# A change to a kernel

A Trainium2 kernel in Tile. Each change is traced through the code before it is run; then its result is given, and at the end why.

## The inputs

From the reference program:

~~~python
kernel_name = 'mk_decoder_postln_d1_seqx_r4_4fc5f6'
~~~

The reference program's inputs, by name, type and shape:

~~~text
x: float32 [2, 512, 1024]
ctx_4096: float32 [2, 1024, 1024]
L0_attn_wq: float32 [4096, 1024]
L0_attn_wk: float32 [1024, 1024]
L0_attn_wv: float32 [1024, 1024]
L0_attn_wo: float32 [1024, 4096]
L0_xattn_x1_scale: float32 [1]
L0_xattn_x1_zp: float32 [1]
L0_xattn_x2_scale: float32 [1]
L0_xattn_x2_zp: float32 [1]
L0_ffn_w_gate: float32 [2752, 1024]
L0_ffn_w_up: float32 [2752, 1024]
L0_ffn_w_down: float32 [1024, 2752]
~~~

## The kernel

This version passes the check below. Parts that the changes do not touch are left out, as marked.

~~~python
from contextlib import ExitStack
import concourse.bass as bass
import concourse.tile as tile
from concourse import mybir
from concourse.bass import ts
from concourse.masks import make_identity
from concourse._compat import with_exitstack
F32 = mybir.dt.float32
BF16 = mybir.dt.bfloat16
I32 = mybir.dt.int32
F32R = mybir.dt.float32r
AF = mybir.ActivationFunctionType
ALU = mybir.AluOpType
AX = mybir.AxisListType
PSUM = bass.MemoryType.PSUM
P = 128
B = 2
N = 512
NT = B * N
D = 1024
KC = D // P
NTT = NT // P
TPB = N // P
NQ = 32
NKV = 8
G = NQ // NKV
M = 1024
INTER = 2752
NCHUNK = INTER // P
REST = INTER - NCHUNK * P
HALF = 512
BLOCK = P // G
KH = KC // 2
NH = N // 2
Q4 = D // 4
LN_EPS = 1e-5
QSCALE = P ** -0.5
# ... lines 38 to 43 stand in the diff
    r0 = pool.tile([P, 1], F32, tag="ln_r0", name="ln_r0")
    nc.vector.reciprocal(r0, sd)
    c = pool.tile([P, 1], F32, tag="ln_c", name="ln_c")
    nc.vector.scalar_tensor_tensor(c, r0, r0, ve, ALU.mult, ALU.mult)
    nc.vector.tensor_scalar(c, c, -0.5, 1.5, ALU.mult, ALU.add)
    r = pool.tile([P, 1], F32, tag="ln_r", name="ln_r")
    nc.vector.tensor_tensor(r, r0, c, ALU.mult)
    return r
def layer_norm(nc, pool, x):
    stats = pool.tile([P, 2, 6], F32, tag="ln_stats", name="ln_stats")
    for h in range(2):
        nc.vector.bn_stats(stats[:, h, :], x[:, ts(h, HALF)])
# ... lines 56 to 60 left out
    nc.vector.tensor_scalar(x, x, mv[:, 0:1], r, ALU.subtract, ALU.mult)
def strassen_right(nc, pool, x, name):
    b11, b12, b21, b22 = (x[:, ts(k, KH), ts(n, NH)] for k in range(2) for n in range(2))
    t = pool.tile([P, 4, KH, NH], F32, tag="t", name=name)
    t1, t2, t3, t4 = (t[:, k] for k in range(4))
# ... lines 66 to 70 left out
def strassen_left(nc, tc, pool, w, name):
    a11, a12, a21, a22 = (w[:, h, ts(k, KH)] for h in range(2) for k in range(2))
    s = pool.tile([P, 3, KH, P], F32, tag="s", name=name)
    s1, s2, s4 = (s[:, k] for k in range(3))
# ... lines 75 to 79 left out
def strassen(nc, spaces, work, left, right, outs, name):
    c11, c12, c21, c22 = outs
    def like(y):
        return y if len(c11.shape) == 2 else y.rearrange("p (k c) -> p k c", c=c11.shape[2])
    def product(ps, k, start):
        for c in range(KH):
            nc.tensor.matmul(ps, left[k - 1][:, c, :], right[k - 1][:, c, :],
                             start=start and c == 0, stop=c == KH - 1, skip_group_check=True)
    def bank(k):
        return spaces[k // 2].tile([P, NH], F32, tag="p", name=f"prod{k}_{name}")
    p1, u2, u3 = (work.tile([P, NH], F32, tag=f"st{k}", name=f"st{k}_{name}", bufs=1) for k in range(3))
    one, two = bank(0), bank(1)
    product(one, 1, True)
    nc.scalar.copy(p1, one)
    yield
    product(two, 6, True)
    nc.vector.tensor_tensor(u2, two, p1, ALU.add)
    yield
    roomy = spaces[0] is not spaces[1]
    if roomy:
        three = bank(2)
        product(three, 5, True)
        yield
    product(one, 2, False)
    nc.scalar.copy(c11, like(one))
    yield
    product(two, 7, False)
    nc.vector.tensor_tensor(u3, two, p1, ALU.add)
    yield
    if roomy:
        nc.vector.tensor_tensor(c22, like(three), like(u3), ALU.add)
        four = bank(3)
        product(four, 4, True)
        nc.vector.tensor_tensor(c21, like(four), like(u3), ALU.add)
        yield
    else:
        three = bank(2)
        product(three, 5, True)
        nc.vector.tensor_tensor(c22, like(three), like(u3), ALU.add)
        yield
        product(two, 4, False)
        nc.vector.tensor_tensor(c21, like(two), like(p1), ALU.add)
        yield
    product(three, 3, False)
    nc.vector.tensor_tensor(c12, like(three), like(u2), ALU.add)
    yield
class Background:
    def __init__(self):
        self.queue = []
    def add(self, steps, share=1):
        self.queue.append([steps, share, 0])
    def step(self):
        while self.queue:
            item = self.queue[0]
# ... lines 134 to 136 left out
            try:
                next(item[0])
                return
            except StopIteration:
                self.queue.pop(0)
    def drain(self):
        while self.queue:
            for _ in self.queue.pop(0)[0]:
                pass
def attention(nc, tc, consts, xbuf, tpool, wpool, ps_p, ps_y, dram, kept, complete, between):
    ident, mask_i, keep_cur = consts
    xT_d, wq_d, wk_d, wv_d = dram
    with ExitStack() as ctx:
        qpool = ctx.enter_context(tc.tile_pool(name="a_q", bufs=2))
        kvpool = ctx.enter_context(tc.tile_pool(name="a_kv", bufs=2))
# ... lines 152 to 158 stand in the diff
        order = [(b, g, j) for b, g in groups for j in range(PAIRS)]
        weights, lefts, right = {}, {}, {}
        def load_weight(n):
            if n >= len(order):
                return
            _, g, j = order[n]
            w = wpool.tile([P, 2, KC, P], F32, tag="w", name=f"w_{n}")
            for h in range(2):
                src = (wv_d if h else wk_d)[g] if j == 0 else wq_d[g * G + 2 * (j - 1) + h]
                nc.sync.dma_start(out=w[:, h], in_=src)
            weights[n] = w
        def prepare(n):
            if n < len(order):
                lefts[n] = strassen_left(nc, tc, wpool, weights[n], f"s_{n}")
        def load_x(b):
            xT = xbuf.tile([P, KC, N], F32, tag=f"x{b}", name=f"xT{b}")
            for c in range(KC):
                if b == 0 and c in (0, 1, 3, 5):
                    these = slice(c, c + (1 if c == 0 else 3 if c == 5 else 2))
                    for h, src in enumerate((wk_d, wv_d)):
                        nc.sync.dma_start(out=weights[0][:, h, these], in_=src[0][:, these])
                queue = nc.scalar if b == 0 else nc.sync
# ... lines 181 to 183 left out
        weights[0] = wpool.tile([P, 2, KC, P], F32, tag="w", name="w_0")
        x0 = load_x(0)
        load_weight(1)
        qT, kT, vT, v, vd = {}, {}, {}, {}, {}
# ... lines 188 to 201 left out
        def project(n):
            b, g, j = order[n]
            if j == 0:
                c1 = kT[b, g] = kvpool.tile([P, N], F32, tag="kT", name=f"kT_{n}")
                c2 = vT[b, g] = kvpool.tile([P, N], F32, tag="vT", name=f"vT_{n}", bufs=1)
            else:
                if j == 1:
                    qT[b, g] = qpool.tile([P, N // BLOCK, G, BLOCK], F32, tag="qT", name=f"qT_{b}_{g}")
# ... lines 210 to 214 left out
            outs = [c[:, ts(half, c.shape[1] // 2)] for c in (c1, c2) for half in range(2)]
            for k, _ in enumerate(strassen(nc, (ps_p, ps_y if b == 0 else ps_p), work, lefts.pop(n), right[b], outs, n)):
                if k == 4:
                    prepare(n + 1)
                elif k == 6:
                    load_weight(n + 2)
                yield
        def transpose_v(b, g):
            ps = ps_t.tile([P, TPB, P], F32, tag="t", name=f"vtr_{b}_{g}")
            for i in range(TPB):
                nc.tensor.transpose(ps[:, i, :], vT[b, g][:, ts(i, P)], ident)
            v[b, g] = kvpool.tile([P, TPB, P], F32, tag="v", name=f"v_{b}_{g}")
            nc.scalar.copy(v[b, g], ps)
            vd[b, g] = kvpool.tile([P, TPB - 1, P], F32, tag="vd", name=f"vd_{b}_{g}")
            nc.vector.tensor_tensor(vd[b, g], v[b, g][:, 1:], v[b, g][:, : TPB - 1], ALU.subtract)
        def pieces(m):
            b, g = groups[m]
            for j in range(PAIRS):
                yield from project(m * PAIRS + j)
# ... lines 234 to 263 stand in the diff
            total = work.tile([P, G], F32, tag="total", name=f"total_{b}_{g}_{i}")
            for h in range(G):
                nc.scalar.activation(
                    s[:, h, :], s[:, h, :], AF.Exp, bias=top[:, h : h + 1], scale=QSCALE,
                    accum_out=total[:, h : h + 1],
                )
            inv = work.tile([P, G], F32, tag="inv", name=f"inv_{b}_{g}_{i}")
            nc.vector.reciprocal(inv, total)
            nc.vector.tensor_tensor(s, s, inv.unsqueeze(2).to_broadcast([P, G, P]), ALU.mult)
            return s
        def transpose_p(b, g, i, s):
            ps = ps_t.tile([P, G, P], F32, tag="t", name=f"pt_{b}_{g}_{i}")
            for c in range(G):
                nc.tensor.transpose(ps[:, :, ts(c, BLOCK)], s[:, c, :], ident)
            cur = work.tile([P, G, P], F32, tag="cur", name=f"cur_{b}_{g}_{i}", bufs=1)
            if i == 0:
                nc.vector.tensor_copy(cur, ps)
                return cur, None
            both = work.tile([P, G, P], F32, tag="both", name=f"both_{b}_{g}_{i}", bufs=1)
# ... lines 283 to 289 stand in the diff
                return
# ... lines 291 to 324 stand in the diff
        for m, (b, g) in enumerate(groups):
            if m + 1 == NKV:
                x1 = load_x(1)
# ... lines 328 to 359 stand in the diff
        load(n)
    yield
    x = respool.tile([P, TPB, D], F32, tag="xres", name=f"xres{b}")
# ... lines 363 to 412 stand in the diff
        self.ident, self.ident_bf, self.ones_bf = consts
        self.sc_d = sc_d
        self.a2, self.base = {}, {}
    def constants(self):
        nc, sc_d, one = self.nc, self.sc_d, self.pools[0]
        self.par = par = one.tile([P, 4], F32, tag="par", name="par")
        for k in range(4):
            nc.sync.dma_start(out=par[:, k : k + 1], in_=sc_d[k].partition_broadcast(P))
        self.inv = inv = one.tile([P, 4], F32, tag="inv", name="inv")
        self.tc.keep_in_program_order(nc.vector.reciprocal(inv[:, 0:1], par[:, 0:1]))
        nc.vector.reciprocal(inv[:, 2:3], par[:, 2:3])
        self.s12 = one.tile([P, 1], F32, tag="s12", name="s12")
        nc.vector.tensor_tensor(self.s12, par[:, 0:1], par[:, 2:3], ALU.mult)
        self.c12 = c12 = one.tile([P, 2], F32, tag="c12", name="c12")
        for k in range(2):
            nc.vector.tensor_scalar(c12[:, k : k + 1], par[:, 2 * k + 1 : 2 * k + 2], -1.0, QMID, ALU.mult, ALU.add)
        self.kcc = one.tile([P, 1], F32, tag="kcc", name="kcc")
        nc.vector.scalar_tensor_tensor(self.kcc, c12[:, 0:1], float(M), c12[:, 1:2], ALU.mult, ALU.mult)
        self.down = one.tile([P, 1], F32, tag="down", name="down")
        self.tc.keep_in_program_order(nc.vector.memset(self.down, -(RND + QMID)))
# ... lines 433 to 441 left out
    def whole(self, out, tmp, total=None):
        return self.nc.scalar.activation(out, tmp, AF.Identity, bias=self.down, accum_out=total)
    def context(self, b):
        nc = self.nc
        one, raw, work, ps_p = self.pools
# ... lines 447 to 449 left out
        for c in range(KC):
            r = raw.tile([P, D], F32, tag="raw", name=f"raw_{b}_{c}")
            nc.sync.dma_start(out=r, in_=self.ctx_d[b, ts(c, P), :])
            a = one.tile([P, D], BF16, tag=f"a2_{c}", name=f"a2_{b}_{c}")
            self.quantise(r, 1, r)
            yield
            self.tc.keep_in_program_order(self.whole(a, r))
            a2.append(a)
            yield
        base = self.base[b] = one.tile([P, D], F32, tag="base", name=f"base_{b}")
        for e in range(2):
            pairs = raw.tile([P, KC // 2, HALF], BF16, tag="raw", name=f"pairs_{b}_{e}")
            for c in range(KC // 2):
                first, second = (a2[2 * c + k][:, ts(e, HALF)] for k in range(2))
                add = nc.vector.tensor_tensor(pairs[:, c], first, second, ALU.add)
                if c == 0:
                    self.tc.keep_in_program_order(add)
            ps = ps_p.tile([P, HALF], F32, tag="p", name=f"cs_{b}_{e}")
            for c in range(KC // 2):
                nc.tensor.matmul(ps, self.ones_bf, pairs[:, c], start=c == 0, stop=c == KC // 2 - 1)
            nc.vector.tensor_scalar(base[:, ts(e, HALF)], ps, self.c12[:, 0:1], self.kcc, ALU.mult, ALU.add)
        yield
# ... lines 472 to 479 stand in the diff
            layer_norm(nc, work, x)
            tmp = raw.tile([P, D], F32, tag="raw", name=f"tmp_{t}")
            a1 = work.tile([P, D], BF16, tag="a1", name=f"a1_{t}", bufs=1)
            rows = work.tile([P, 1], F32, tag="rows", name=f"rows_{t}")
            self.quantise(x, 0, tmp)
            self.whole(a1, tmp, rows)
            nc.vector.tensor_tensor(rows, rows, self.c12[:, 1:2], ALU.mult)
            yield
            a1T = work.tile([P, KC, P], BF16, tag="a1T", name=f"a1T_{t}", bufs=1)
            ps = ps_p.tile([P, KC, P], BF16, tag="p", name=f"q_{t}")
            for c in range(KC):
                nc.tensor.transpose(ps[:, c, :], a1[:, ts(c, P)], self.ident_bf)
            nc.scalar.copy(a1T, ps)
            yield
            for e in range(2):
                half = ts(e, HALF)
                ps = ps_p.tile([P, HALF], F32, tag="p", name=f"m_{t}_{e}")
                for c in range(KC):
                    nc.tensor.matmul(ps, a1T[:, c, :], a2[c][:, half], start=c == 0, stop=c == KC - 1)
# ... lines 499 to 501 left out
            yield
            for e in range(2):
                ps = ps_p.tile([P, KC // 2, P], F32, tag="p", name=f"x2_{t}_{e}")
                for c in range(KC // 2):
                    nc.tensor.transpose(ps[:, c, :], x[:, ts(e * (KC // 2) + c, P)], self.ident)
                nc.scalar.copy(x2T[:, ts(e, KC // 2), ts(i, P)], ps)
            if t in self.spill:
                nc.sync.dma_start(out=self.spill[t], in_=x)
            yield
def load_factors(nc, pool, gate_up, m, name):
    wgu_d, rest_d, sums = gate_up
    w = pool.tile([P, 4, KH, P], F32, tag="w", name=f"wgu_{name}")
    if m == NCHUNK:
        rest = w[:, 0:2].rearrange("p a c i -> p (a c) i")
        nc.sync.dma_start(out=rest, in_=rest_d)
        return rest
    s = pool.tile([P, 3, KH, P], F32, tag="s", name=f"sgu_{name}")
    nc.sync.dma_start(out=w[:, 0:2], in_=wgu_d[m, :, 0].rearrange("p (j c) i -> p j c i", j=2))
    nc.sync.dma_start(out=s, in_=sums[m][:, 0:3])
# ... lines 521 to 535 stand in the diff
        units = [(b, m) for b in range(B) for m in range(PER)]
        held_from = len(units) - HELD
        acc, raw, halves, acts = {}, {}, {}, {}
        def load_unit(u):
            if u < len(units) and u not in left:
                left[u] = load_factors(nc, wpool, gate_up, units[u][1], u)
        def load_down(u):
            m = units[u][1]
            w = raw[u] = wdp.tile([P, D], F32, tag="wd", name=f"wd_{u}", bufs=1)
            rows = P if m < NCHUNK else REST
            if rows < P:
                nc.gpsimd.memset(w[rows:], 0.0)
            nc.sync.dma_start(out=w[:rows], in_=wd_d[m * P : m * P + rows, :])
        def split(u):
            slot = (u - PER) % 8 if u >= PER else 0
            if slot in (3, 4):
                if slot == 3:
                    room_x.append(xbuf.tile([P, 4, D], F32R, tag="x0", name=f"halves_{u}"))
                hi, lo = (room_x[-1][:, 2 * (slot - 3) + k] for k in range(2))
            else:
                places = [(wdp, "hi"), (wdp, "lo")]
                if slot == 5:
                    places = [(one_pool, "base"), (raw_pool, "raw")]
                elif slot > 5:
                    places = [(stream, "right")] * 2
                hi, lo = (pool.tile([P, D], F32R, tag=tag, name=f"{name}_{u}")
                          for name, (pool, tag) in zip(("hi", "lo"), places))
            nc.scalar.copy(hi, raw[u])
            nc.vector.tensor_tensor(lo, raw[u], hi.bitcast(F32), ALU.subtract)
            halves[u] = (hi, lo)
        def activate(u, g, up):
            if u < PER:
                act = acts[u] = inter.tile([P, N], F32R, tag="act", name=f"act_{u}")
            else:
                act = acts[u] = one_pool.tile([P, N], F32R, tag=f"a2_{(u - PER) % 8}", name=f"act_{u}")
            a = work.tile([P, N], F32, tag="a", name=f"sg_{u}")
# ... lines 572 to 575 left out
            a = work.tile([P, N], F32, tag="a", name=f"mag_{u}")
            r = work.tile([P, N], F32, tag="r", name=f"rnd_{u}", bufs=1)
            nc.scalar.activation(a, g, AF.Abs)
            nc.scalar.activation(g, g, AF.Sign)
            nc.vector.tensor_scalar(r, a, RND, RND, ALU.add, ALU.subtract)
            nc.vector.tensor_tensor(a, r, a, ALU.is_gt)
            nc.vector.tensor_tensor(r, r, a, ALU.subtract)
            nc.vector.tensor_tensor(act, r, g, ALU.mult)
        def gate_up_tiles(u):
            return [work.tile([P, N], F32, tag=tag, name=f"{tag}_{u}") for tag in ("g", "u")]
        def rest_unit(u, b):
# ... lines 587 to 593 stand in the diff
            nc.scalar.copy(up[:REST], ps[REST:])
            activate(u, g, up)
        def down_parts(ps, us, i, e, start, stop):
            parts = [(acts[v], half) for v in us for half in halves[v]]
            for k, (act, half) in enumerate(parts):
                nc.tensor.matmul(ps, act[:, ts(i, P)], half[:, ts(e, HALF)],
                                 start=start and k == 0, stop=stop and k == len(parts) - 1)
        def down(us, i, e):
            b, m = units[us[0]]
            t = b * TPB + i
            ps = ps_d.tile([P, HALF], F32, tag="d", name=f"d_{us[0]}_{i}_{e}")
            down_parts(ps, us, i, e, True, True)
            if m == 0:
                if e == 0:
                    acc[t] = accp.tile([P, D], F32, tag=f"acc{i}", name=f"acc{t}")
                nc.vector.tensor_copy(acc[t][:, ts(e, HALF)], ps)
            else:
                nc.vector.tensor_tensor(acc[t][:, ts(e, HALF)], ps, acc[t][:, ts(e, HALF)], ALU.add)
            if us[-1] % PER == NCHUNK and e == 1:
                x = stream.tile([P, 2, HALF], F32, tag="right", name=f"fin_x_{t}").rearrange("p a b -> p (a b)")
                nc.sync.dma_start(out=x, in_=spill[t])
                ends.append((t, x))
        def whole_numbers(r, m, a, sign, sums):
            for k, y in enumerate(sums):
                part = ts(k, y.shape[-1])
# ... lines 619 to 624 left out
        def finish(t, x, sums=None):
            if sums is None:
                sums = [acc[t]]
                a = wdp.tile([P, D], F32, tag="wd", name=f"fin_{t}", bufs=1)
                rm = raw_pool.tile([P, 2, D], BF16, tag="raw", name=f"fin_r_{t}")
# ... lines 630 to 648 left out
        def room(t):
            w = wpool.tile([P, 2 * D], F32, tag="w", name=f"fin_{t}")
            rm = w[:, D:].bitcast(BF16).rearrange("p (k d) -> p k d", k=2)
            return w[:, :D], rm, wpool.tile([P, D], BF16, tag="s", name=f"fin_s_{t}")
        def finish_last(t, x, sums):
            a, rm, sign = room(t)
            stats = work.tile([P, 2, 6], F32, tag="stats", name="stats", bufs=1)
            for k, y in enumerate(sums):
                part = ts(k, HALF)
# ... lines 658 to 663 left out
            ve = work.tile([P, 1], F32, tag="ve", name=f"ve_{t}")
            nc.vector.tensor_scalar(ve, mv[:, 1:2], LN_EPS, None, ALU.add)
            rs = inverse_root(nc, work, ve)
            shift = work.tile([P, 1], F32, tag="shift", name=f"shift_{t}")
            nc.vector.scalar_tensor_tensor(shift, mv[:, 0:1], -1.0, rs, ALU.mult, ALU.mult)
            one, two = x[:, :HALF], x[:, HALF:]
            nc.scalar.activation(one, one, AF.Identity, bias=shift, scale=rs)
            nc.vector.tensor_scalar(two, two, mv[:, 0:1], rs, ALU.subtract, ALU.mult)
            nc.scalar.dma_start(out=out[ts(t, P), :HALF], in_=one)
            nc.sync.dma_start(out=out[ts(t, P), HALF:], in_=two)
        todo, since, ends, room_x = [], [], [], []
        for u, (b, m) in enumerate(units):
            load_down(u)
            load_unit(u + 1)
            if m == NCHUNK:
                if b == 0:
                    finish_between()
                    right[1] = strassen_right(nc, tpool, x2T[1], "t2_1")
                rest_unit(u, b)
# ... lines 683 to 689 stand in the diff
                        todo = []
                    between(k)
                    if k in (2, 5) and ends:
                        norm(*finish(*ends.pop(0)))
                activate(u, g, up)
            split(u)
            since.append(u)
            if u < held_from and (len(since) == (4 if b else 2) or u + 1 == held_from):
                assert not todo
                todo = [(since, i, e) for i in range(TPB) for e in range(2)]
# ... lines 700 to 703 left out
        for i in range(TPB):
            t, ps = TPB + i, []
            for e in range(2):
                pool, tag = (ps_d, "d") if i % 2 == 0 else (ps_p, "p")
                ps.append(pool.tile([P, HALF], F32, tag=tag, name=f"d_last_{i}_{e}"))
                nc.tensor.matmul(ps[e], ident, acc[t][:, ts(e, HALF)], start=True, stop=False)
# ... lines 710 to 715 left out
            if i < TPB - 1:
                ended.append(finish(t, xres[t], ps))
            if i:
                norm(*ended.pop(0))
        finish_last(t, xres[t], ps)
@with_exitstack
# ... lines 722 to 749 stand in the diff
    tpool = ctx.enter_context(tc.tile_pool(name="tpool", bufs=1))
    scratch = ctx.enter_context(tc.tile_pool(name="scratch", bufs=1, space=bass.MemoryType.DRAM))
    pools = (
        ctx.enter_context(tc.tile_pool(name="b_one", bufs=1)),
        ctx.enter_context(tc.tile_pool(name="b_raw", bufs=1)),
        ctx.enter_context(tc.tile_pool(name="b_work", bufs=2)),
# ... lines 756 to 786 stand in the diff
            nc.vector.tensor_tensor(b12, b22, b12, ALU.subtract)
# ... lines 788 to 810 stand in the diff
            nc.vector.tensor_tensor(a21, a11, a21, ALU.subtract)
# ... lines 812 to 833 stand in the diff
        for u in range(2):
            if u not in left:
# ... lines 836 to 852 stand in the diff
        behind.drain()
# ... lines 854 to 860 stand in the diff
    from concourse.bass_utils import run_bass_kernel_spmd
    a = {k: np.asarray(v) for k, v in inputs.items()}
    x = a["x"].reshape(NT, D)
    def heads(w, n):
        return w.reshape(n, P, KC, P).transpose(0, 3, 2, 1)
    gu = np.stack([a["L0_ffn_w_gate"], a["L0_ffn_w_up"]]).reshape(2, INTER, KC, P)
    wgu = gu[:, : NCHUNK * P].reshape(2, NCHUNK, P, KC, P).transpose(1, 4, 0, 3, 2)
    wgu_rest = gu[:, NCHUNK * P :].reshape(2 * REST, KC, P).transpose(2, 1, 0)
    wd = a["L0_ffn_w_down"].T
    arrays = {
        "x": x,
        "xT": x.T,
        "ctx": a["ctx_4096"],
        "wq": heads(a["L0_attn_wq"], NQ),
        "wk": heads(a["L0_attn_wk"], NKV),
        "wv": heads(a["L0_attn_wv"], NKV),
        "wo": a["L0_attn_wo"].T.reshape(NKV, 2, 2, P, 2, HALF).transpose(1, 4, 3, 0, 2, 5).reshape(4, P, NKV, 2, HALF),
        "s1": a["L0_xattn_x1_scale"],
# ... lines 879 to 896 left out
~~~

## The check

Each version is built for the chip and then run in the instruction-level simulator with its race detector on. The run must end, and the outputs must be finite and agree with the reference within bounds. A version can fail by a data race, a semaphore race, a deadlock, NaN or inf, wrong values, a read of memory that it has not written, or a refusal by the build. The simulator fills memory that was never written with NaN and refuses most reads of bytes that still belong to an earlier tile. Tile gives a tile its slot at its first write; tiles of one tag take their slots in the order in which the code first writes them, while other ready work may be reordered; a deadlock over slots is found when the kernel is built.

## Change 1, to the kernel above

~~~diff
--- before.py
+++ after.py
@@ -38,6 +38,8 @@
 RND = 8388608.0
 QMID = 128.0
 MASKED = -3.0e38
+HQ = HALF // 2
+SLOT = {1: 0, 2: 1, 3: 6, 4: 3, 5: 4, 6: 5, 7: 2}
 def inverse_root(nc, pool, ve):
     sd = pool.tile([P, 1], F32, tag="ln_sd", name="ln_sd")
     nc.scalar.activation(sd, ve, AF.Sqrt)
@@ -152,7 +154,7 @@
         work = ctx.enter_context(tc.tile_pool(name="a_work", bufs=2))
         ps_s = ctx.enter_context(tc.tile_pool(name="ps_s", bufs=1, space=PSUM))
         ps_t = ctx.enter_context(tc.tile_pool(name="ps_t", bufs=1, space=PSUM))
-        ps_o = ctx.enter_context(tc.tile_pool(name="ps_o", bufs=1, space=PSUM))
+        factors = ctx.enter_context(tc.tile_pool(name="a_factors", bufs=1)).tile([P, 7, 7, P], F32, tag="factors", name="factors")
         groups = [(b, g) for b in range(B) for g in range(NKV)]
         STEPS = 6
         PAIRS = 1 + G // 2
@@ -234,30 +236,33 @@
                 if j == 0:
                     transpose_v(b, g)
                     yield
-        def scores(b, g, i):
+        def scores(b, g, i, meanwhile):
             s = work.tile([P, G, P], F32, tag="s", name=f"s_{b}_{g}_{i}")
-            ps = ps_s.tile([P, G, 2 * P // BLOCK, BLOCK], F32, tag="s", name=f"ps_{b}_{g}_{i}")
-            for c in range(G):
-                at = i * P + c * BLOCK
-                cut = max(P - at, 0)
-                nc.tensor.matmul(
-                    ps[:, c, cut // BLOCK : G + 1].rearrange("p d w -> p (d w)"),
-                    qT[b, g][:, G * i + c].rearrange("p h w -> p (h w)"),
-                    kT[b, g][:, at - P + cut : at + BLOCK], start=True, stop=True,
-                )
-            blocks = s.rearrange("p c (k w) -> p (c k) w", w=BLOCK)
-            mixed = blocks[:, 0:16:5]
             if i == 0:
                 nc.gpsimd.memset(s, MASKED)
-            else:
-                nc.scalar.copy(mixed, ps[:, :, 0])
-            for d in range(1, G):
-                if i:
-                    nc.scalar.copy(blocks[:, d:16:5][:, : G - d], ps[:, : G - d, d])
-                nc.scalar.copy(blocks[:, 16 - 4 * d : 16 : 5][:, :d], ps[:, G - d :, d])
-            nc.vector.copy_predicated(
-                mixed, mask_i.unsqueeze(1).to_broadcast([P, G, BLOCK]), ps[:, :, G]
-            )
+            for pair in range(G // 2):
+                ps = ps_s.tile([P, 2, 2 * P // BLOCK, BLOCK], F32, tag="s", name=f"ps_{b}_{g}_{i}_{pair}")
+                for k in range(2):
+                    c = 2 * pair + k
+                    at = i * P + c * BLOCK
+                    cut = max(P - at, 0)
+                    nc.tensor.matmul(
+                        ps[:, k, cut // BLOCK : G + 1].rearrange("p d w -> p (d w)"),
+                        qT[b, g][:, G * i + c].rearrange("p h w -> p (h w)"),
+                        kT[b, g][:, at - P + cut : at + BLOCK], start=True, stop=True,
+                    )
+                for k in range(2):
+                    c = 2 * pair + k
+                    if i:
+                        nc.scalar.copy(s[:, c, c * BLOCK :], ps[:, k, : G - c].rearrange("p d w -> p (d w)"))
+                    if c:
+                        nc.scalar.copy(s[:, c, : c * BLOCK], ps[:, k, G - c : G].rearrange("p d w -> p (d w)"))
+                mixed = s.rearrange("p c (k w) -> p (c k) w", w=BLOCK)[:, 10 * pair : 10 * pair + 6 : 5]
+                nc.vector.copy_predicated(
+                    mixed, mask_i.unsqueeze(1).to_broadcast([P, 2, BLOCK]), ps[:, :, G]
+                )
+                if pair == 0:
+                    meanwhile()
             top = work.tile([P, G], F32, tag="top", name=f"top_{b}_{g}_{i}")
             nc.vector.tensor_reduce(top, s, AX.X, ALU.max)
             nc.vector.tensor_scalar(top, top, -QSCALE, None, ALU.mult)
@@ -283,7 +288,6 @@
             nc.vector.tensor_tensor(cur, ps, keep_cur.unsqueeze(1).to_broadcast([P, G, P]), ALU.mult)
             nc.scalar.copy(both, ps)
             return cur, both
-        outputs = {}
         def weigh(pending, meanwhile):
             if pending is None:
                 meanwhile()
@@ -291,34 +295,31 @@
             b, g, i, s = pending
             cur, both = transpose_p(b, g, i, s)
             meanwhile()
-            ps = ps_o.tile([P, G, P], F32, tag="o", name=f"o_{b}_{g}_{i}")
+            ps = ps_t.tile([P, G, P], F32, tag="t", name=f"o_{b}_{g}_{i}")
             if i == 0:
                 nc.tensor.matmul(ps, v[b, g][:, 0, :], cur, start=True, stop=True)
             else:
                 nc.tensor.matmul(ps, v[b, g][:, i - 1, :], both, start=True, stop=False)
                 nc.tensor.matmul(ps, vd[b, g][:, i - 1, :], cur, start=False, stop=True)
             half, place = divmod(i, 2)
-            if place == 0:
-                outputs[b, g, half] = work.tile([P, 2, 2, NH], F32, tag=f"oT{half}", name=f"oT_{b}_{g}_{half}", bufs=2 - half)
-            nc.scalar.copy(outputs[b, g, half][:, :, :, ts(place, P)], ps.rearrange("p (k j) t -> p k j t", k=2))
-            if i == TPB - 1:
-                keep(b, g)
-                if g == NKV - 1:
-                    complete.add(b)
-        def keep(b, g):
-            a11, a12, a21, a22 = (outputs[b, g, h][:, k] for h in range(2) for k in range(2))
-            t = work.tile([P, 3, 2, NH], F32, tag="oS", name=f"oS_{b}_{g}", bufs=1)
-            s4, s1, s2 = (t[:, k] for k in range(3))
-            nc.vector.tensor_tensor(s1, a21, a22, ALU.add)
+            nc.scalar.copy(factors[:, 2 * half : 2 * half + 2, 2 * place : 2 * place + 2],
+                           ps.rearrange("p (k j) t -> p k j t", k=2))
+            if place:
+                keep(b, g, half)
+            if i == TPB - 1 and g == NKV - 1:
+                complete.add(b)
+        def left_sums(a11, a12, a21, a22, s1, s2, s4):
+            tc.keep_in_program_order(nc.vector.tensor_tensor(s1, a21, a22, ALU.add))
             nc.vector.tensor_tensor(s2, s1, a11, ALU.subtract)
             nc.vector.tensor_tensor(a21, a11, a21, ALU.subtract)
             nc.vector.tensor_tensor(s4, a12, s2, ALU.subtract)
-            to = kept[b]
-            nc.sync.dma_start(out=to[:, 0:2, g], in_=outputs[b, g, 0])
-            nc.sync.dma_start(out=to[:, 3, g], in_=a22)
-            nc.sync.dma_start(out=to[:, 4:6, g], in_=t[:, 1:3])
-            nc.sync.dma_start(out=to[:, 6, g], in_=a21)
-            nc.sync.dma_start(out=to[:, 2, g], in_=s4)
+        def keep(b, g, half):
+            own = slice(2 * half, 2 * half + 2)
+            left_sums(*(factors[:, own, k] for k in range(7)))
+            if half:
+                left_sums(*(factors[:, k] for k in range(7)))
+            for k in (3, 4, 5, 2, 6) if half else (0, 1):
+                nc.sync.dma_start(out=kept[b][:, g, k], in_=factors[:, k])
         for _ in pieces(0):
             pass
         pending = None
@@ -328,32 +329,50 @@
                 right[1] = strassen_right(nc, tpool, x1, "t_1")
             rest = pieces(m + 1) if m + 1 < len(groups) else iter(())
             for i in range(TPB):
-                s = scores(b, g, i)
-                weigh(pending, lambda: next(rest, None) or between(b, g, i))
-                pending = b, g, i, s
-                for _ in range(STEPS - 1):
+                def other():
                     next(rest, None)
                     between(b, g, i)
+                s = scores(b, g, i, other)
+                weigh(pending, other)
+                pending = b, g, i, s
+                for _ in range(STEPS - 2):
+                    other()
             for _ in rest:
                 pass
         weigh(pending, lambda: between(B - 1, NKV - 1, TPB))
-def project_out(nc, b, xres, spaces, psum, kept, complete, wo_d, sums, x_d):
+def project_out(nc, tc, b, xres, spaces, psum, kept, complete, wo_d, sums, x_d, gap):
     respool, stream, work = spaces
     LAST = NKV - 1
-    steps = [(q, k, s) for q in range(2) for k in (1, 6, 2, 7, 5, 4, 3) for s in range(LAST + 1)]
-    steps[: 2 * NKV] = [(0, k, s) for k in (1, 6) for s in range(LAST)] + [(0, k, LAST) for k in (1, 6)]
-    AHEAD = 3
-    loaded = {}
+    grow = {1: (True, ((0, 1), (1, 0), (1, 1))), 2: (False, ((0, 0),)), 6: (True, ((0, 1),)),
+            7: (False, ((1, 1),)), 4: (False, ((1, 0),)), 5: (True, ((1, 1),)), 3: (False, ((0, 1),))}
+    steps = [(k, g) for k in grow for g in range(NKV)]
+    AHEAD = 2
+    loaded, rights = {}, {}
     def load(n):
         if n >= len(steps):
             return
-        q, k, s = steps[n]
-        left = stream.tile([P, 2, P], F32, tag="left", name=f"ol_{b}_{n}")
-        nc.sync.dma_start(out=left, in_=kept[:, k - 1, s, :, ts(q, P)])
-        right = stream.tile([P, 2, HALF], F32, tag="right", name=f"or_{b}_{n}")
+        k, g = steps[n]
+        left = stream.tile([P, 7, P], F32, tag="left", name=f"ol_{b}_{n}")
+        nc.sync.dma_start(out=left, in_=kept[:, g, SLOT[k]])
+        right = stream.tile([P, 2, 2, HQ], F32, tag="right", name=f"or_{b}_{n}")
         src = wo_d[(0, 2, 3)[k - 1]] if k <= 3 else sums[:, k - 4]
-        nc.sync.dma_start(out=right, in_=src[:, s])
+        nc.sync.dma_start(out=right.rearrange("p j e c -> p j (e c)"), in_=src[:, g])
         loaded[n] = left, right
+    def right_sums(n):
+        if n >= len(steps):
+            yield
+            return
+        right = loaded[n][1]
+        b11, b12, b21, b22 = (right[:, j, e] for j in range(2) for e in range(2))
+        t = stream.tile([P, 3, HQ], F32, tag="sums", name=f"ot_{b}_{n}", bufs=2)
+        t1, t2, t4 = (t[:, j] for j in range(3))
+        tc.keep_in_program_order(nc.vector.tensor_tensor(t1, b12, b11, ALU.subtract))
+        nc.vector.tensor_tensor(t2, b22, t1, ALU.subtract)
+        yield
+        tc.keep_in_program_order(nc.vector.tensor_tensor(b12, b22, b12, ALU.subtract))
+        nc.vector.tensor_tensor(t4, b21, t2, ALU.subtract)
+        rights[n] = dict(zip(range(1, 8), (b11, b21, b22, t4, t1, t2, b12)))
+        yield
     while b and (b - 1, "tokens") not in complete:
         yield
     for n in range(AHEAD):
@@ -363,50 +382,56 @@
     for i in range(TPB):
         nc.sync.dma_start(out=x[:, i], in_=x_d[ts(b * TPB + i, P), :])
         xres[b * TPB + i] = x[:, i]
-    for n, (q, k, s) in enumerate(steps):
-        while n + AHEAD < len(steps) and steps[n + AHEAD][2] == LAST and b not in complete:
+    for _ in right_sums(0):
+        yield
+    banks = [psum.tile([P, 2, HQ], F32, tag="p", name=f"y{k}_{b}") for k in range(4)]
+    places = {1: (0, 0), 6: (0, 1), 7: (1, 0), 2: (2, 0), 3: (2, 1), 4: (3, 0), 5: (3, 1)}
+    order = list(places)
+    def read(k):
+        w = work.tile([P, 4, HQ], F32, tag="y", name=f"yw_{b}_{k}")
+        p1, u4, u2, u3 = (w[:, j] for j in range(4))
+        q1, q6, q7, q5 = banks[0][:, 0], banks[0][:, 1], banks[1][:, 0], banks[3][:, 1]
+        add = lambda out, in0, in1: nc.vector.tensor_tensor(out, in0, in1, ALU.add)
+        nc.scalar.copy(p1, q1)
+        tc.keep_in_program_order(add(u2, q6, p1))
+        add(u3, q7, u2)
+        add(u4, q5, u2)
+        rows = w[:, 0:2], u3.unsqueeze(1).to_broadcast([P, 2, HQ])
+        grown = banks[2], banks[3]
+        to = [[x[:, 2 * h + q, ts(e, HALF)].rearrange("p (e c) -> p e c", e=2) for q in range(2)] for h, e in grow[k][1]]
+        if len(to) == 1:
+            for q in range(2):
+                add(to[0][q], grown[q], to[0][q])
+            for q in range(2):
+                add(to[0][q], rows[q], to[0][q])
+        else:
+            whole = w[:, 0:2], w[:, 2:4]
+            for q in range(2):
+                add(whole[q], grown[q], rows[q])
+            for block in to:
+                for q in range(2):
+                    add(block[q], whole[q], block[q])
+    for n, (k, g) in enumerate(steps):
+        while n + AHEAD < len(steps) and steps[n + AHEAD][1] == LAST and b not in complete:
             yield
         load(n + AHEAD)
-        left, right = loaded.pop(n)
-        if s == 0:
-            if k in (1, 6, 5):
-                ps = psum.tile([P, HALF], F32, tag="p", name=f"y_{b}_{n}")
-                if k == 1:
-                    one = ps
-                    p1, u2, u3 = (work.tile([P, HALF], F32, tag=f"y{j}", name=f"y{j}_{b}_{n}") for j in range(3))
-                elif k == 6:
-                    two = ps
-                else:
-                    three = ps
-        ps = one if k in (1, 2) else three if k in (5, 3) else two
-        for c in range(2):
-            nc.tensor.matmul(
-                ps, left[:, c], right[:, c],
-                start=k in (1, 6, 5) and s == 0 and c == 0, stop=s == LAST and c == 1,
-                skip_group_check=True,
-            )
-        if s == LAST:
-            c11, c12, c21, c22 = (x[:, 2 * h + q, ts(e, HALF)] for h in range(2) for e in range(2))
-            add = lambda out, in0, in1: nc.vector.tensor_tensor(out, in0, in1, ALU.add)
-            if k == 1:
-                nc.scalar.copy(p1, one)
-            elif k == 6:
-                add(u2, two, p1)
-            elif k == 2:
-                add(c11, one, c11)
-            elif k == 7:
-                add(u3, two, p1)
-            elif k == 5:
-                add(u3, three, u3)
-                add(c22, u3, c22)
-            elif k == 4:
-                add(p1, two, p1)
-                add(c21, p1, c21)
-            else:
-                add(u2, three, u2)
-                add(c12, u2, c12)
-                complete.add((b, q))
-        yield
+        left, mine = loaded.pop(n)[0], rights.pop(n)
+        following = right_sums(n + 1)
+        for part in (order[:4], order[4:]):
+            for j in part:
+                bank, half = places[j]
+                nc.tensor.matmul(
+                    banks[bank][:, half], left[:, SLOT[j]], mine[j],
+                    start=grow[k][0] and g == 0 and half == 0, stop=g == LAST, skip_group_check=True,
+                )
+            next(following, None)
+            if g == LAST and part[-1] == order[-1]:
+                read(k)
+                if k in (5, 3):
+                    complete.add((b, 1 if k == 5 else 0))
+                for _ in range(gap):
+                    yield
+            yield
 class Cross:
     def __init__(self, tc, consts, pools, xres, ctx_d, sc_d, spill):
         self.tc, self.nc, self.pools, self.xres, self.ctx_d, self.spill = tc, tc.nc, pools, xres, ctx_d, spill
@@ -472,8 +497,8 @@
     def tokens(self, b, x2T, complete):
         nc, a2, base = self.nc, self.a2[b], self.base[b]
         one, raw, work, ps_p = self.pools
-        for i in (0, 2, 1, 3):
-            while (b, i % 2) not in complete:
+        for i in (2, 3, 0, 1):
+            while (b, i // 2) not in complete:
                 yield
             t = b * TPB + i
             x = self.xres[t]
@@ -521,15 +546,13 @@
     nc.sync.dma_start(out=w[:, 2], in_=wgu_d[m, :, 1, KH:])
     nc.sync.dma_start(out=w[:, 3], in_=sums[m][:, 3])
     return w[:, 0], w[:, 1], s[:, 2], w[:, 2], s[:, 0], s[:, 1], w[:, 3]
-def feed_forward(nc, tc, ident, xres, spill, x2T, xbuf, tpool, wpool, left, right, gate_up, wd_d, pools, stream, out, between, finish_between):
+def feed_forward(nc, tc, ident, xres, spill, x2T, xbuf, tpool, wpool, left, right, gate_up, wd_d, pools, stream, ps_y, out, between, finish_between):
     one_pool, raw_pool, b_work, ps_p = pools
     with ExitStack() as ctx:
         accp = ctx.enter_context(tc.tile_pool(name="c_acc", bufs=1))
         work = ctx.enter_context(tc.tile_pool(name="c_work", bufs=2))
-        inter = ctx.enter_context(tc.tile_pool(name="c_inter", bufs=5))
+        inter = ctx.enter_context(tc.tile_pool(name="c_inter", bufs=3))
         wdp = ctx.enter_context(tc.tile_pool(name="c_wd", bufs=3))
-        ps_gu = ctx.enter_context(tc.tile_pool(name="ps_gu", bufs=2, space=PSUM))
-        ps_hu = ctx.enter_context(tc.tile_pool(name="ps_hu", bufs=2, space=PSUM))
         ps_d = ctx.enter_context(tc.tile_pool(name="ps_d", bufs=2, space=PSUM))
         PER = NCHUNK + 1
         HELD = 8
@@ -587,7 +610,7 @@
             g, up = gate_up_tiles(u)
             nc.gpsimd.memset(g[REST:], 0.0)
             nc.gpsimd.memset(up[REST:], 0.0)
-            ps = ps_gu.tile([P, N], F32, tag="p", name=f"rest_{u}")
+            ps = ps_p.tile([P, N], F32, tag="p", name=f"rest_{u}")
             for c in range(KC):
                 nc.tensor.matmul(ps, left[u][:, c], x2T[b][:, c], start=c == 0, stop=c == KC - 1)
             nc.scalar.copy(g[:REST], ps[:REST])
@@ -683,7 +706,7 @@
             else:
                 g, up = gate_up_tiles(u)
                 outs = g[:, :NH], g[:, NH:], up[:, :NH], up[:, NH:]
-                for k, _ in enumerate(strassen(nc, (ps_gu, ps_hu), work, left.pop(u), right[b], outs, u)):
+                for k, _ in enumerate(strassen(nc, (ps_p, ps_y if b else ps_p), work, left.pop(u), right[b], outs, u)):
                     if k == (0 if m == 0 else 3):
                         for args in todo:
                             down(*args)
@@ -722,28 +745,29 @@
 def decoder_layer(ctx, tc, x, xT, ctx_kv, wq, wk, wv, wo, s1, z1, s2, z2, wgu, wgu_rest, wd, out):
     nc = tc.nc
     const = ctx.enter_context(tc.tile_pool(name="const", bufs=1))
-    resid = ctx.enter_context(tc.tile_pool(name="resid", bufs=1))
-    stream = ctx.enter_context(tc.tile_pool(name="stream", bufs=4))
-    y_work = ctx.enter_context(tc.tile_pool(name="y_work", bufs=1))
     ident = const.tile([P, P], F32, tag="ident", name="ident")
     make_identity(nc, ident)
     ident_bf = const.tile([P, P], BF16, tag="ident_bf", name="ident_bf")
     nc.vector.tensor_copy(ident_bf, ident)
     ones_bf = const.tile([P, P], BF16, tag="ones_bf", name="ones_bf")
     nc.gpsimd.memset(ones_bf, 1.0)
-    ones = const.tile([P, P], F32, tag="ones", name="ones")
-    nc.gpsimd.memset(ones, 1.0)
-    mask = const.tile([P, P], F32, tag="mask", name="mask")
-    nc.gpsimd.affine_select(
-        out=mask, in_=ones, compare_op=ALU.is_ge, fill=0.0, base=0, pattern=[[-1, P]], channel_multiplier=1
-    )
     mask_i = const.tile([P, BLOCK], I32, tag="mask_i", name="mask_i")
-    for h in range(G):
-        nc.vector.tensor_copy(mask_i[ts(h, BLOCK)], mask[ts(h, BLOCK), ts(h, BLOCK)])
     keep_cur = const.tile([P, P], F32, tag="keep_cur", name="keep_cur")
-    nc.gpsimd.affine_select(
-        out=keep_cur, in_=ones, compare_op=ALU.is_ge, fill=0.0, base=0, pattern=[[1, P]], channel_multiplier=-1
-    )
+    with tc.tile_pool(name="masks", bufs=1) as masks:
+        ones = masks.tile([P, P], F32, tag="ones", name="ones")
+        nc.gpsimd.memset(ones, 1.0)
+        mask = masks.tile([P, P], F32, tag="mask", name="mask")
+        nc.gpsimd.affine_select(
+            out=mask, in_=ones, compare_op=ALU.is_ge, fill=0.0, base=0, pattern=[[-1, P]], channel_multiplier=1
+        )
+        for h in range(G):
+            nc.vector.tensor_copy(mask_i[ts(h, BLOCK)], mask[ts(h, BLOCK), ts(h, BLOCK)])
+        nc.gpsimd.affine_select(
+            out=keep_cur, in_=ones, compare_op=ALU.is_ge, fill=0.0, base=0, pattern=[[1, P]], channel_multiplier=-1
+        )
+    resid = ctx.enter_context(tc.tile_pool(name="resid", bufs=1))
+    stream = ctx.enter_context(tc.tile_pool(name="stream", bufs=3))
+    y_work = ctx.enter_context(tc.tile_pool(name="y_work", bufs=1))
     xres = {}
     xbuf = ctx.enter_context(tc.tile_pool(name="xbuf", bufs=1))
     wpool = ctx.enter_context(tc.tile_pool(name="weights", bufs=2))
@@ -756,31 +780,32 @@
         ctx.enter_context(tc.tile_pool(name="ps_p", bufs=2, space=PSUM)),
     )
     spill = {t: scratch.tile([P, D], F32, tag=f"spill{t}", name=f"spill{t}") for t in range(TPB)}
-    kept = [scratch.tile([P, 7, NKV, 2, NH], F32, tag=f"kept{b}", name=f"kept{b}") for b in range(B)]
+    kept = [scratch.tile([P, NKV, 7, 7, P], F32, tag=f"kept{b}", name=f"kept{b}") for b in range(B)]
+    ps_y = ctx.enter_context(tc.tile_pool(name="ps_y", bufs=4, space=PSUM))
     cross = Cross(tc, (ident, ident_bf, ones_bf), pools, xres, ctx_kv, (s1, z1, s2, z2), spill)
     behind, aside, ahead = Background(), Background(), Background()
     x2T, sums, complete = {}, [], set()
     gate_up = wgu, wgu_rest, sums
     wo_sums = scratch.tile([P, 4, NKV, 2, HALF], F32, tag="wo_sums", name="wo_sums")
-    def output(b, psum):
-        return project_out(nc, b, xres, (resid, stream, y_work), psum, kept[b], complete, wo, wo_sums, x)
+    def output(b):
+        return project_out(nc, tc, b, xres, (resid, stream, y_work), ps_y, kept[b], complete, wo, wo_sums, x, 2 if b else 4)
     def cross_tokens(b):
+        while ahead.queue:
+            yield
         x2T[b] = xbuf.tile([P, KC, N], F32, tag=f"x{b}", name=f"x2T{b}")
         yield from cross.tokens(b, x2T[b], complete)
         complete.add((b, "tokens"))
-    def sum_output_weights(pool):
+    def weights_room(in_first):
+        return (stream, "right") if in_first else (pools[1], "raw")
+    def sum_output_weights():
         steps = [(g, j, q) for g in range(NKV) for j in range(2) for q in range(2)]
-        def load(g, j, q):
-            w = pool.tile([P, 4, Q4], F32, tag="w", name=f"wo_{g}_{j}_{q}")
+        for n, (g, j, q) in enumerate(steps):
+            pool, tag = weights_room(in_first[0])
+            w = pool.tile([P, 4, Q4], F32, tag=tag, name=f"wo_{g}_{j}_{q}")
             nc.sync.dma_start(out=w, in_=wo[:, :, g, j, ts(q, Q4)].rearrange("k p e -> p k e"))
-            return w
-        ahead = load(*steps[0])
-        for n, (g, j, q) in enumerate(steps):
-            w = ahead
-            if n + 1 < len(steps):
-                ahead = load(*steps[n + 1])
+            yield
             b11, b12, b21, b22 = (w[:, k] for k in range(4))
-            t = pool.tile([P, 3, Q4], F32, tag="s", name=f"wo_sum_{g}_{j}_{q}")
+            t = stream.tile([P, 3, Q4], F32, tag="sums", name=f"wo_sum_{g}_{j}_{q}", bufs=2)
             t4, t1, t2 = (t[:, k] for k in range(3))
             tc.keep_in_program_order(nc.vector.tensor_tensor(t1, b12, b11, ALU.subtract))
             nc.vector.tensor_tensor(t2, b22, t1, ALU.subtract)
@@ -788,23 +813,17 @@
             nc.vector.tensor_tensor(t4, b21, t2, ALU.subtract)
             nc.sync.dma_start(out=wo_sums[:, 0:3, g, j, ts(q, Q4)], in_=t)
             nc.sync.dma_start(out=wo_sums[:, 3, g, j, ts(q, Q4)], in_=b12)
-            yield
-    def sum_weights(pool):
-        steps = [(m, k) for m in range(NCHUNK) for k in range(0, KH, 2)]
-        def load(m, k):
-            w = pool.tile([P, 2, 2, 2, P], F32, tag="w", name=f"raw_{m}_{k}")
+    def sum_weights():
+        for m, k in [(m, k) for m in range(NCHUNK) for k in range(0, KH, 2)]:
+            pool, tag = weights_room(in_first[0])
+            w = pool.tile([P, 2, 2, 2, P], F32, tag=tag, name=f"raw_{m}_{k}")
             src = wgu[m].rearrange("p h (j c) i -> p (h j) c i", j=2)
             nc.sync.dma_start(out=w.rearrange("p h j c i -> p (h j) c i"), in_=src[:, :, k : k + 2])
-            return w
-        ahead = load(*steps[0])
-        for n, (m, k) in enumerate(steps):
-            w = ahead
-            if n + 1 < len(steps):
-                ahead = load(*steps[n + 1])
+            yield
             if k == 0:
                 sums.append(scratch.tile([P, 4, KH, P], F32, tag=f"sums{m}", name=f"sums{m}"))
             a11, a12, a21, a22 = (w[:, h, j] for h in range(2) for j in range(2))
-            s = pool.tile([P, 3, 2, P], F32, tag="s", name=f"sum_{m}_{k}")
+            s = stream.tile([P, 3, 2, P], F32, tag="sums", name=f"sum_{m}_{k}", bufs=2)
             s1_, s2_, s4_ = (s[:, q] for q in range(3))
             tc.keep_in_program_order(nc.vector.tensor_tensor(s1_, a21, a22, ALU.add))
             nc.vector.tensor_tensor(s2_, s1_, a11, ALU.subtract)
@@ -812,22 +831,23 @@
             nc.vector.tensor_tensor(s4_, a12, s2_, ALU.subtract)
             nc.sync.dma_start(out=sums[m][:, 0:3, k : k + 2], in_=s)
             nc.sync.dma_start(out=sums[m][:, 3, k : k + 2], in_=a21)
-            yield
     def in_attention(b, g, i):
         calls[0] += 1
         place = calls[0] % 6
         if (b, g, i, place) == (0, 2, 0, 1):
             behind.add(cross.context(0), 5)
+        if (b, g, i, place) == (1, 0, 0, 1):
+            in_first[0] = False
         if (b, g, i, place) == (1, 0, 1, 1):
-            behind.add(output(0, ps_y))
-            behind.add(output(1, pools[3]))
+            behind.add(output(0))
+            behind.add(output(1))
             aside.add(cross_tokens(0))
         behind.step()
-        if place == 0:
+        if place in (0, 2, 4) if b else place == 0:
             aside.step()
-            if b and g == NKV - 1:
-                prepare_feed_forward()
-        if (place == 0 and (b or g or i)) or (place == 3 and b == 0 and i % 2):
+        if place == 0 and b and g == NKV - 1:
+            prepare_feed_forward()
+        if (place == 0 and (b or g or i)) or (place == 3 and i % 2):
             ahead.step()
     left, right = {}, {}
     def prepare_feed_forward():
@@ -836,17 +856,16 @@
                 left[u] = load_factors(nc, wpool, gate_up, u, u)
         if not right and (0, "tokens") in complete:
             right[0] = strassen_right(nc, tpool, x2T[0], "t2_0")
-    calls = [0]
-    with tc.tile_pool(name="s_prep", bufs=2) as prep, tc.tile_pool(name="ps_y", bufs=2, space=PSUM) as ps_y:
-        ahead.add(sum_output_weights(prep))
-        ahead.add(sum_weights(prep))
-        attention(nc, tc, (ident, mask_i, keep_cur), xbuf, tpool, wpool, pools[3], ps_y,
-                  (xT, wq, wk, wv), kept, complete, in_attention)
-        aside.drain()
-        ahead.drain()
+    calls, in_first = [0], [True]
+    ahead.add(sum_output_weights())
+    ahead.add(sum_weights())
+    attention(nc, tc, (ident, mask_i, keep_cur), xbuf, tpool, wpool, pools[3], ps_y,
+              (xT, wq, wk, wv), kept, complete, in_attention)
+    aside.drain()
+    ahead.drain()
     prepare_feed_forward()
     def in_feed_forward(k):
-        if k in (1, 5):
+        if k in (1, 3, 5):
             aside.step()
         behind.step()
     def finish_between():
@@ -854,7 +873,7 @@
         aside.drain()
     aside.add(cross.context(1))
     aside.add(cross_tokens(1))
-    feed_forward(nc, tc, ident, xres, spill, x2T, xbuf, tpool, wpool, left, right, gate_up, wd, pools, stream, out, in_feed_forward, finish_between)
+    feed_forward(nc, tc, ident, xres, spill, x2T, xbuf, tpool, wpool, left, right, gate_up, wd, pools, stream, ps_y, out, in_feed_forward, finish_between)
 def kernel(**inputs):
     import numpy as np
     import concourse.bacc as bacc
~~~

### Trace

1. Hunks in order.
- Constants `HQ` = 256 and `SLOT` are added.
- `ps_o` goes. `factors` [P,7,7,P] F32 arrives, 25088 B per partition.
- `scores` works in two pairs, `ps_s` shrinks from two banks to one, and `meanwhile` is called inside.
- `weigh` takes its output bank from `ps_t`. `keep` forms two-level sums in `factors`, then stores to `kept`.
- The attention loop makes its calls through `other`.
- `project_out` becomes two-level: four `ps_y` banks, `left` [P,7,P], tag "sums", one `read` per outer product.
- `tokens` takes order 2, 3, 0, 1.
- `feed_forward`: `c_inter` goes from 5 bufs to 3, and `ps_gu`/`ps_hu` are replaced by `ps_p`/`ps_y`.
- `decoder_layer`: a scoped mask pool, `stream` from 4 bufs to 3, `ps_y` with 4 bufs, `kept` reshaped.
- The weights to be summed are now loaded into stream "right" or "raw". The schedule of `ahead` and `aside` changes.

2. PSUM banks. Attention: `ps_s` [P,2,8,32] F32 is 2048 B, one bank; `ps_t` 1, `ps_p` 2, `ps_y` 4, total 8. Feed-forward: 2 + 4 + `ps_d` 2 = 8. It fits.

3. Does `SLOT` name the right factors? `left_sums` receives a11, a12, a21, a22, s1, s2, s4 at 0..6 and turns a21 into s3. Products 1..7 need a11, a12, s4, a22, s1, s2, s3, which are 0, 1, 6, 3, 4, 5, 2. This equals `SLOT`. `rights` gives b11, b21, b22, t4, t1, t2, b12, the former order.

4. Are `factors` all written before use? For i = 0..3 the copy fills outer `2*half`..+1 and inner `2*place`..+1. `keep(…,0)` makes inner 4, 5, 6, 2 for outer 0 and 1. `keep(…,1)` does the same for outer 2 and 3, then sums whole rows of seven. Outer 0, 1 are stored at half 0, and 3, 4, 5, 2, 6 at half 1. Every byte has its writer first.

5. Do two products in one bank destroy each other? Order is 1, 6, 7, 2, 3, 4, 5, with half 0 first in each shared bank, and only half 0 carries `start`. The Trainium skill's PSUM page says that the first flag clears the bits of the whole 2 KiB bank, so the second half's unflagged matmul overwrites. For k = 2, 7, 4, 3 nothing starts and both halves accumulate. `read` gives c11 = p1+p2, c12 = p1+p6+p5+p3, c21 = p1+p6+p7+p4, c22 = p1+p6+p7+p5. Correct.

6. `read` operands: each `add` has one PSUM input and one SBUF input, which is legal for VectorE. `whole[1]` writes the u2 and u3 places while reading u3: the first row lands on the dead u2 and the second reads each element before replacing it. fp32 `tensor_tensor` stays at 1×, so the overlap is harmless.

7. Can `while ahead.queue: yield` spin for ever in `aside.drain()`? `ahead` has 32 + 42 = 74 yields, so 75 steps empty it. Place 0 gives 63 steps and place 3 at odd i gives 32, total 95. It empties in batch 1, about (1,4,2).

8. Does `output(1)` load `kept[1]` before it is stored? Counting calls from (1,0,0), place 1, as call 0: `output(0)` starts at call 6, row half 1 completes near 123, row half 0 near 143, tokens near 159. `output(1)` then loads g = 6 near call 173, at (1,7,0) place 0. Its first slot, 0, was stored at half 0 of group 6, in (1,6,2). g = 7 waits for `complete`. Ordered.

9. "right" in the prologue: the last `ahead` tile in "right" is consumed at (1,0,0) place 0, before `output(0)` starts at (1,0,1). With AHEAD = 2, tiles n, n+1, n+2 fill three slots. Tag "sums" is shared, but its waiting tile needs only PE matmuls whose operands are already made, or the sums and the store of an `ahead` tile. This closes.

10. `act` with 3 bufs: units are consumed in pairs for batch 0. At u = 2, `down` of 0 and 1 is issued at k = 3, before `act_2`. Three suffice.

11. SBUF. Attention: +6656 (factors), -14336 (prep), +8704 (stream), -2048, -1024, so less than before. Feed-forward: +8704 -2048 -1024 -4096 = +1536 B. The total needs lines left out, so it cannot be formed.

12. Who else uses `stream` with "right", now three slots? `split` has `elif slot > 5: places = [(stream, "right")] * 2`, with `slot = (u - PER) % 8`. PER = 22. For u = 28 the slot is 6: hi_28 and lo_28 take two slots. For u = 29 the slot is 7: hi_29 takes the third and lo_29 needs a fourth. With four bufs each had its own.

13. Can hi_28 be freed before lo_29 is written? In batch 1 `since` reaches four at u = 25, then at u = 29, so units 26..29 form one `todo`, issued at u = 30, k = 3. Each `down` is one accumulation over all `halves[v]` of the four units, and hi_28 is read in all eight (i, e) groups.
Every group also reads lo_29 before its `ps_d` bank can be evacuated, and `ps_d` has 2 bufs. Groups 0 and 1 hold both banks awaiting lo_29; groups 2..7 cannot start, so hi_28 keeps its readers. lo_29 waits for hi_28's slot, and hi_28's release waits for matmuls that wait for lo_29. Reordering cannot break this cycle.

14. The held tail repeats it: u = 36 and 37 have slots 6 and 7, and their four halves are needed together by the last sums. By contrast, the four `fin_x` tiles at u = 22 can be freed one at a time by `norm(*finish(...))`.

15. Weighing. The arithmetic, PSUM flags and store order hold up. The slot cycle on "right" is certain on every schedule and is met while the kernel is built. The unformed feed-forward space total is only a possibility. The forecast is a deadlock over the `stream` slots.

Verdict before the run: it deadlocks (chance of passing: 4 in 100).

### Result

The version deadlocked.

~~~text
DeadlockException: Deadlock detected!
Tile wd_30_11818 (needed by I-11819, InstDMACopy from kernel.py::571) is waiting for a slot of tag 'wd' of pool 'c_wd' (bufs=1); all of that tag's slots are held by wd_29_11748.
Tile lo_29_11815 (needed by I-11817, InstTensorTensor from kernel.py::587) is waiting for a slot of tag 'right' of pool 'stream' (bufs=3); all of that tag's slots are held by hi_28_11744, hi_29_11814, lo_28_11745.
Tile d_26_1_0_11873 (needed by I-11874, InstMatmult from kernel.py::622) is waiting for a slot of tag 'd' of pool 'ps_d' (bufs=2); all of that tag's slots are held by d_26_0_0_11853, d_26_0_1_11863.
Tile act_34_12309 (needed by I-12322, InstTensorTensor from kernel.py::606) is waiting for a slot of tag 'a2_4' of pool 'b_one' (bufs=1); all of that tag's slots are held by act_26_11592.
Tile rnd_35_12384 (needed by I-12387, InstTensorScalarPtr from kernel.py::603) is waiting for a slot of tag 'r' of pool 'c_work' (bufs=1); all of that tag's slots are held by rnd_34_12316.
Tile g_36_12403 (needed by I-12429, InstTensorCopy from kernel.py::106) is waiting for a slot of tag 'g' of pool 'c_work' (bufs=2); all of that tag's slots are held by g_34_12185, g_35_12333.
Tile prod1_37_12527 (needed by I-12533, InstMatmult from kernel.py::88) is waiting for a slot of tag 'p' of pool 'ps_p' (bufs=2); all of that tag's slots are held by prod0_36_12408, prod0_37_12526.
Tile wgu_39_12585 (needed by I-12587, InstDMACopy from kernel.py::544) is waiting for a slot of tag 'w' of pool 'weights' (bufs=2); all of that tag's slots are held by wgu_37_12397, wgu_38_12515.
Tile sgu_39_12586 (needed by I-12588, InstDMACopy from kernel.py::545) is waiting for a slot of tag 's' of pool 'weights' (bufs=2); all of that tag's slots are held by sgu_37_12398, sgu_38_12516.
[cut]
~~~

## Trying a fix

Steps 12 to 14 found it: lo_29 waits for "right", whose 3 slots hold hi_28, lo_28 and hi_29; d_26_1_0 waits behind two d_26 banks. A fourth home is needed; `y_work`'s "y" holds 4096 B and is idle after `behind.drain()`. The message is cut.

~~~diff
--- before.py
+++ after.py
@@ -547,5 +547,5 @@
     nc.sync.dma_start(out=w[:, 3], in_=sums[m][:, 3])
     return w[:, 0], w[:, 1], s[:, 2], w[:, 2], s[:, 0], s[:, 1], w[:, 3]
-def feed_forward(nc, tc, ident, xres, spill, x2T, xbuf, tpool, wpool, left, right, gate_up, wd_d, pools, stream, ps_y, out, between, finish_between):
+def feed_forward(nc, tc, ident, xres, spill, x2T, xbuf, tpool, wpool, left, right, gate_up, wd_d, pools, stream, y_work, ps_y, out, between, finish_between):
     one_pool, raw_pool, b_work, ps_p = pools
     with ExitStack() as ctx:
@@ -581,5 +581,5 @@
                     places = [(one_pool, "base"), (raw_pool, "raw")]
                 elif slot > 5:
-                    places = [(stream, "right")] * 2
+                    places = [(stream, "right"), (y_work, "y") if slot == 7 else (stream, "right")]
                 hi, lo = (pool.tile([P, D], F32R, tag=tag, name=f"{name}_{u}")
                           for name, (pool, tag) in zip(("hi", "lo"), places))
@@ -874,5 +874,5 @@
     aside.add(cross.context(1))
     aside.add(cross_tokens(1))
-    feed_forward(nc, tc, ident, xres, spill, x2T, xbuf, tpool, wpool, left, right, gate_up, wd, pools, stream, ps_y, out, in_feed_forward, finish_between)
+    feed_forward(nc, tc, ident, xres, spill, x2T, xbuf, tpool, wpool, left, right, gate_up, wd, pools, stream, y_work, ps_y, out, in_feed_forward, finish_between)
 def kernel(**inputs):
     import numpy as np
~~~

Units 28 and 29, and later 36 and 37, now take three "right" slots and one "y" slot. lo_29 is released by the sums issued at u = 30, before lo_37 needs the place. The last `read` ends before batch 1 of the feed-forward, and the tile fills "y" exactly, so no space is added. The remaining risk is a fault that the deadlock hid, such as one in the cut part of the message. Chance of passing: 84 in 100.

The patched version passed the check.

The pass confirms that the fourth home closes the cycle on "right", and that nothing hidden behind it fails the check; the patched version was not run on a chip. The patch cures the fault, as it lowers the demand to three tiles, and keeps the whole change. It gives up only the independence of "y", whose slot now passes from `read` to lo_29 and lo_37. Issuing the sums of units 26 to 29 in pairs would not mend even the first cycle: units 28 and 29 would form one pair, whose accumulations still read all four halves together.

## Why change 1 failed

The rule that decides it: a tile gets its slot at its first write, and a slot held by an earlier tile is free only after that tile's last use. Tiles that each of several accumulations reads therefore each need a slot when the accumulations outnumber their PSUM banks. `bufs=4` on `stream` protected the untouched lines of `split`, which ask for two halves from each of two units.

On a chip. The build stops while the instructions are being ordered, so no program exists and nothing reaches a chip.

The trace in hindsight. The forecast of the trace was right, and steps 12 and 13 decided it.

Step 7's count holds: the loop `for g in range(NKV) for j in range(2) for q in range(2)` gives 8·2·2 = 32, and NCHUNK = 21 with two values of k gives 42, so 74 yields.

Step 6 is false where it says "each `add` has one PSUM input and one SBUF input": `add(to[0][q], rows[q], to[0][q])` and `add(block[q], whole[q], block[q])` read two SBUF operands and none in PSUM. No `add` reads two PSUM operands, so its conclusion that they are legal stands.

Step 14's cycle at units 36 and 37 was never reached by itself, since the build stopped at the earlier one. Step 11's open total is answered in that the patched version was built and passed. Step 8's call counts rest partly on left-out lines of `Background.step`.

To carry over. When a pool's `bufs` is lowered, count for every user of each tag, including users in functions the diff leaves alone, how many of its tiles must be alive together; here the eight (i, e) groups that all read the same halves, with only two `ps_d` banks, set that number.
